# A change to a kernel

A Trainium2 kernel in Tile for eight cores. Each change is traced through the code before it is run; then its result is given, and at the end why.

## The inputs

From the reference program:

~~~python
kernel_name = 'mk_adaln_d1_jaxref_r8_d61b3a'
_drawn_inputs = setup_float32
def setup_float32(seed: int=0):
    np.random.seed(seed)
    _w = jnp.asarray
    def _L0_attn_setup():
        import jax, jax.numpy as jnp
        import numpy as np
        INFTY_APPROX = 1e+30
        ROTARY_BASE = 10000.0
        ATTN_SCALE = 1.0 / 128.0
        def rope(x):
            T, D = (x.shape[-2], x.shape[-1])
            half = D // 2
            pos = jnp.arange(T, dtype=jnp.float32)[:, None]
            freqs = jnp.power(ROTARY_BASE, -jnp.arange(half, dtype=jnp.float32) / half)[None, :]
            rad = pos * freqs
            cos = jnp.cos(rad).astype(x.dtype)
            sin = jnp.sin(rad).astype(x.dtype)
            even, odd = jnp.split(x, 2, axis=-1)
            r_even = even * cos - odd * sin
            r_odd = even * sin + odd * cos
            return jnp.concatenate([r_even, r_odd], axis=-1)
        key = jax.random.key(0)
        ks = jax.random.split(key, 5)
        B, T, M, H, D = (2, 256, 256, 16, 128)
        stddev = M ** (-0.5)
        return {'x': jax.random.normal(ks[0], (B, T, M), dtype=jnp.float32), 'wq': stddev * jax.random.normal(ks[1], (M, H, D), dtype=jnp.float32), 'wk': stddev * jax.random.normal(ks[2], (M, H, D), dtype=jnp.float32), 'wv': stddev * jax.random.normal(ks[3], (M, H, D), dtype=jnp.float32), 'wo': stddev * jax.random.normal(ks[4], (H, D, M), dtype=jnp.float32)}
    _L0_attn_in = _L0_attn_setup()
    def _L0_ffn_setup():
        import jax, jax.numpy as jnp
        import numpy as np
        B, S, H, E, K, I = (2, 128, 256, 32, 8, 96)
        key = jax.random.key(0)
        ks = jax.random.split(key, 5)
        scaled = lambda k, shp, fan: jax.random.normal(k, shp, jnp.float32) * fan ** (-0.5)
        return {'hidden_states': jax.random.normal(ks[0], (B, S, H), jnp.float32), 'router_w': scaled(ks[1], (E, H), H), 'w_gate': scaled(ks[2], (E, H, I), H), 'w_up': scaled(ks[3], (E, H, I), H), 'w_down': scaled(ks[4], (E, I, H), I)}
    _L0_ffn_in = _L0_ffn_setup()
    _L0_c = _w((lambda *s: np.random.randn(*s).astype(np.float32) * 0.05)(4, 256))
    _L0_wmod = _w((lambda *s: np.random.randn(*s).astype(np.float32) * 0.05)(256, 6 * 256) * 256 ** (-0.5))
    _d = {'L0_attn_x': _L0_attn_in['x'], 'L0_attn_wq': _L0_attn_in['wq'], 'L0_attn_wk': _L0_attn_in['wk'], 'L0_attn_wv': _L0_attn_in['wv'], 'L0_attn_wo': _L0_attn_in['wo'], 'L0_ffn_router_w': _L0_ffn_in['router_w'], 'L0_ffn_w_gate': _L0_ffn_in['w_gate'], 'L0_ffn_w_up': _L0_ffn_in['w_up'], 'L0_ffn_w_down': _L0_ffn_in['w_down'], 'L0_c': _L0_c, 'L0_wmod': _L0_wmod}
    _x0 = _d['L0_attn_x']
    _d['L0_attn_x'] = jax.random.normal(jax.random.fold_in(jax.random.key(0), 1), (4, 512, 256), dtype=_x0.dtype)
    del _x0
    return _d
def setup_float32(seed=0):
    import zlib
    import numpy as np
    out = dict(_drawn_inputs(seed))
    spreads = {}
    factors = {'L0_attn_wq': 7.871, 'L0_attn_wk': 7.798}
    for name, (base, spread) in spreads.items():
        noise = np.random.default_rng([zlib.crc32(name.encode()), seed]).standard_normal(out[name].shape)
        drawn = base * np.exp(spread * noise) if base else spread * noise
        out[name] = jnp.asarray(drawn.astype(out[name].dtype))
    for name, factor in factors.items():
        out[name] = (out[name] * factor).astype(out[name].dtype)
    return out
def setup_inputs():
    return {k: jnp.asarray(v).astype(jnp.bfloat16) for k, v in setup_float32(0).items()}
~~~

## The kernel

This version passes the check below.

~~~python
import numpy as np
import ml_dtypes
import concourse.bass as bass
import concourse.tile as tile
from concourse import mybir
from concourse.libnrt import (
    PhysicalAddress,
    get_dma_mask_from_physical,
    logical_to_physical_core_id,
)
BF = mybir.dt.bfloat16
F32 = mybir.dt.float32
AF = mybir.ActivationFunctionType
OP = mybir.AluOpType
ENG = mybir.EngineType
T, M, D, HL = 512, 256, 128, 8
E, I = 32, 96
NT = E * I // 128
def input_shard_spec():
    ab = ("core_a", "core_b")
    return {
        "L0_attn_x": (ab, None, None),
        "L0_attn_wq": (None, "hbm", None),
        "L0_attn_wk": (None, "hbm", None),
        "L0_attn_wv": (None, "hbm", None),
        "L0_attn_wo": ("hbm", None, None),
        "L0_c": (ab, None),
    }
def rope_tables():
    half = D // 2
    pos = np.arange(T, dtype=np.float32)[None, :]
    fr = np.power(np.float32(10000.0), -np.arange(half, dtype=np.float32) / half)[:, None]
    rad = pos * fr
    c, s = np.cos(rad), np.sin(rad)
    return np.concatenate([c, c], 0), np.concatenate([-s, s], 0)
def peer(arm, rank):
    lg = arm.logical - arm.logical % 8 + rank
    ph = logical_to_physical_core_id(lg, arm.node_id_4, trn_type="TRN2")
    return ph, PhysicalAddress.from_phys(ph)
def pick(mask, taken, n):
    free = mask & ~taken
    bits = [e for e in range(16) if free >> e & 1][:n]
    assert len(bits) == n, (hex(mask), hex(taken))
    return sum(1 << e for e in bits)
def kernel(tc, ins, outs):
    nc = tc.nc
    out = outs[0]
    x, wq, wk, wv = (ins["L0_attn_" + k] for k in ("x", "wq", "wk", "wv"))
    wo = ins["L0_attn_wo"]
    c, wmod, rw = ins["L0_c"], ins["L0_wmod"], ins["L0_ffn_router_w"]
    wg, wu, wd = (ins["L0_ffn_w_" + k] for k in ("gate", "up", "down"))
    cos_np, sin_np = rope_tables()
    cs_dram = nc.inline_tensor(np.stack([cos_np, sin_np], 1).astype(ml_dtypes.bfloat16), "rope_cs")
    id_dram = nc.inline_tensor(np.eye(128).astype(ml_dtypes.bfloat16), "ident_bf")
    wdr_t = [nc.dram_tensor(f"w_bounce{g}", [E, 128], BF) for g in range(2)]
    with (
        tc.sbuf_pool(name="const", bufs=1) as cp,
        tc.sbuf_pool(name="work", bufs=2) as wp,
        tc.sbuf_pool(name="deep", bufs=3) as dp,
        tc.psum_pool(name="ps", bufs=1) as pp,
    ):
        def bank(name, dtype=F32):
            n = 2 if name in ("a", "s", "o") else 1
            return pp.tile([128, 512 if dtype == F32 else 1024], dtype, name=name, bufs=n)
        x_sb = cp.tile([128, 4, M], BF, name="x_sb")
        c_sb = cp.tile([128, 2], BF, name="c_sb")
        wm_sb = cp.tile([128, 2, 6 * M], BF, name="wm_sb")
        ident = cp.tile([128, 128], BF, name="ident")
        wqk_sb = cp.tile([128, 2, 2, HL * D], BF, name="wqk_sb")
        wv_sb = cp.tile([128, 2, HL * D], BF, name="wv_sb")
        cs_sb = cp.tile([128, 2, T], BF, name="cs_sb")
        wo_sb = cp.tile([128, HL, M], BF, name="wo_sb")
        xo_sb = cp.tile([128, 2, M], BF, name="xo_sb")
        rw_sb = cp.tile([32, M], BF, name="rw_sb")
        wg_sb = cp.tile([128, 2, E * I], BF, name="wg_sb")
        wu_sb = cp.tile([128, 2, E * I], BF, name="wu_sb")
        wd_sb = cp.tile([128, NT, M], BF, name="wd_sb")
        xr = x[0, :, :].rearrange("(t p) m -> p t m", p=128)
        wmr = wmod[:, :].rearrange("(k p) n -> p k n", p=128)
        wqr = [w[:, :, :].rearrange("(k p) h d -> p k (h d)", p=128) for w in (wq, wk)]
        wvr = wv[:, :, :].rearrange("(k p) h d -> p k (h d)", p=128)
        wdr = wd[:, :, :].rearrange("e i m -> (e i) m").rearrange("(t p) m -> p t m", p=128)
        def load_wqk(h0, h1):
            for i in range(2):
                nc.sync.dma_start(wqk_sb[:, i, :, h0 * D:h1 * D], wqr[i][:, :, h0 * D:h1 * D])
        def load_expert_in(*pieces):
            for piece in pieces:
                g, which, k = piece // 4, piece // 2 % 2, piece % 2
                w, w_sb = ((wg, wg_sb), (wu, wu_sb))[which]
                nc.sync.dma_start(
                    w_sb[:, k, :].rearrange("p (e i) -> p e i", e=E)[:, g * 8:(g + 1) * 8, :],
                    w[g * 8:(g + 1) * 8, k * 128:(k + 1) * 128, :].rearrange("e p i -> p e i"),
                )
        def late_loads(h):
            if h == 0:
                load_wqk(4, 6)
            elif h == 1:
                load_wqk(6, 8)
                nc.sync.dma_start(wo_sb[:], wo[:, :, :].rearrange("h d m -> d h m"))
            elif h == 2:
                hbm = nc.sync.partition_id() % 2
                for g in range(2):
                    nc.sync.dma_start(xo_sb[:, g, :], x[0, bass.ds(hbm * 128 + g * 256, 128), :])
                nc.sync.dma_start(rw_sb[:], rw[:, :])
                load_expert_in(0)
            elif h < 5:
                load_expert_in(h - 2)
            elif h < 7:
                load_expert_in(2 * h - 7, 2 * h - 6)
            else:
                load_expert_in(*range(7, 12))
        with tc.manual_schedule(engines={ENG.PE, ENG.Activation, ENG.DVE, ENG.Pool, ENG.SP}):
            nc.scalar.preload_act_table_set("natural_log_exp_and_others")
            nc.sync.dma_start(x_sb[:, 0:2, :], xr[:, 0:2, :])
            nc.sync.dma_start(x_sb[:, 2:4, :], xr[:, 2:4, :])
            nc.sync.dma_start(c_sb[:], c[0, :].rearrange("(k p) -> p k", p=128))
            nc.sync.dma_start(wm_sb[:, :, 0:512], wmr[:, :, 0:512])
            nc.sync.dma_start(ident[:], id_dram[:, :])
            load_wqk(0, 2)
            nc.sync.dma_start(cs_sb[:], cs_dram[:, :, :])
            nc.sync.dma_start(wv_sb[:, :, 0:512], wvr[:, :, 0:512])
            load_wqk(2, 4)
            nc.sync.dma_start(wm_sb[:, :, 512:], wmr[:, :, 512:])
            nc.sync.dma_start(wv_sb[:, :, 512:], wvr[:, :, 512:])
            ones = cp.tile([128, 512], BF, name="ones")
            zeros = cp.tile([128, 128], BF, name="zeros")
            eps = cp.tile([128, 1], F32, name="eps")
            v_sb = cp.tile([128, 4, HL, 132], BF, name="v_sb")
            nc.vector.memset(zeros[:], 0.0)
            nc.vector.memset(ones[:], 1.0)
            nc.vector.memset(eps[:], 1e-5)
            og, og2 = [cp.tile([128, 2, M], BF, name=n) for n in ("og", "og2")]
            gout, gout2 = [cp.tile([128, 2, 8, M], BF, name=n) for n in ("gout", "gout2")]
            part, part2 = [cp.tile([128, 4, M], BF, name=n) for n in ("part", "part2")]
            flags = cp.tile([128, 8, 16], BF, name="flags")
            nc.gpsimd.memset(v_sb[:, :, :, 128:129], 1.0)
            nc.gpsimd.memset(gout[:], 0.0)
            nc.gpsimd.memset(gout2[:], 0.0)
            nc.gpsimd.memset(flags[:], 0.0)
            hv = nc.vector.partition_id() % 2
            with tc.collective(replica_groups=[list(range(8))], shared_outs=[og[:], gout[:], og2[:], gout2[:], flags[:]], sems=9) as cc:
                wacc = [bank("w0"), bank("w1")]
                def clear_wacc(stop):
                    for w in wacc:
                        nc.tensor.matmul(w[:], zeros[:], ones[:], start=True, stop=stop)
                for i in range(5):
                    clear_wacc(i < 4)
                def norm_scale(mv, rs):
                    nc.scalar.activation(rs, mv, AF.Ln, bias=eps[:])
                    nc.scalar.activation(rs, rs, AF.Exp, scale=-0.5)
                sc = cp.tile([128, 2], BF, name="sc")
                ce = cp.tile([128, 2], F32, name="ce")
                st1 = cp.tile([128, 4, 6], F32, name="st1")
                mv1 = cp.tile([128, 4, 2], F32, name="mv1")
                rs1 = cp.tile([128, 4], F32, name="rs1")
                xn = cp.tile([128, 4, M], BF, name="xn")
                modT = cp.tile([128, 8], F32, name="modT")
                hT = cp.tile([128, 2, T], BF, name="hT")
                nc.scalar.activation(ce[:], c_sb[:], AF.Exp, scale=-1.0)
                for g in range(2):
                    gs = slice(2 * g, 2 * g + 2)
                    for t in (2 * g, 2 * g + 1):
                        nc.vector.bn_stats(st1[:, t, :], x_sb[:, t, :])
                        if t == 2:
                            nc.vector.tensor_scalar_add(ce[:], ce[:], 1.0)
                    if g:
                        nc.vector.reciprocal(ce[:], ce[:])
                    for t in (2 * g, 2 * g + 1):
                        nc.vector.bn_aggr(mv1[:, t, :], st1[:, t, :])
                    norm_scale(mv1[:, gs, 1], rs1[:, gs])
                nc.vector.tensor_mul(sc[:], c_sb[:], ce[:])
                mps = bank("a")
                tps = [bank("s", BF) for k in range(2)]
                def keep_warm(n):
                    ps = bank("o")
                    for i in range(n):
                        nc.tensor.matmul(ps[:, 0:512], zeros[:], ones[:], start=True, stop=True)
                for g in range(2):
                    for t in (2 * g, 2 * g + 1):
                        nc.vector.tensor_scalar(xn[:, t, :], x_sb[:, t, :], mv1[:, t, 0:1], rs1[:, t:t + 1],
                                                OP.subtract, OP.mult)
                        for k in range(2):
                            nc.tensor.transpose(tps[k][:, t * 128:(t + 1) * 128],
                                                xn[:, t, k * 128:(k + 1) * 128], ident[:])
                    if g == 0:
                        for j, ch in enumerate((0, 1, 2, 3)):
                            for k in range(2):
                                nc.tensor.matmul(mps[:, j:j + 1], wm_sb[:, k, ch * 128:(ch + 1) * 128],
                                                 sc[:, k:k + 1], start=(k == 0), stop=(k == 1))
                    keep_warm(1 if g == 0 else 4)
                nc.vector.tensor_copy(modT[:, 0:2], mps[:, 0:2])
                nc.vector.tensor_scalar_add(modT[:, 2:4], mps[:, 2:4], 1.0)
                nc.vector.tensor_scalar(hT[:, 0, :], tps[0][:, 0:T], modT[:, 2:3], modT[:, 0:1],
                                        OP.mult, OP.add)
                nc.scalar.activation(hT[:, 1, :], tps[1][:, 0:T], AF.Identity, scale=modT[:, 3:4],
                                     bias=modT[:, 1:2])
                gab = cp.tile([128, 2, M], BF, name="gab")
                rwT = cp.tile([128, 2, E], BF, name="rwT")
                def second_modulation():
                    gps = bank("a")
                    gc = cp.tile([128, 4], F32, name="gc")
                    gs = cp.tile([128, 4], F32, name="gs")
                    dg = cp.tile([128, 4, 128], BF, name="dg")
                    for j, ch in enumerate((4, 5, 10, 11)):
                        for k in range(2):
                            nc.tensor.matmul(gps[:, j:j + 1], wm_sb[:, k, ch * 128:(ch + 1) * 128],
                                             sc[:, k:k + 1], start=(k == 0), stop=(k == 1))
                    nc.vector.tensor_copy(gc[:], gps[:, 0:4])
                    nc.vector.tensor_scalar(gs[:], gc[:], 0.0, 2.0, OP.is_ge, OP.mult)
                    nc.vector.tensor_scalar_sub(gs[:], gs[:], 1.0)
                    nc.vector.tensor_mul(gc[:], gs[:], gc[:])
                    nc.vector.scalar_tensor_tensor(gc[:], gc[:], 0.25, gs[:], OP.max, OP.mult)
                    for j in range(4):
                        nc.vector.tensor_scalar_mul(dg[:, j, :], ident[:], gc[:, j:j + 1])
                    return dg
                def spread_gates(dg):
                    gps2 = bank("a")
                    nc.tensor.matmul(gps2[:], ones[:, 0:128], dg[:].rearrange("p j n -> p (j n)"),
                                     start=True, stop=True)
                    nc.scalar.copy(gab[:].rearrange("p a m -> p (a m)"), gps2[:])
                def router_setup():
                    mps2 = bank("a")
                    for j, ch in enumerate((6, 7, 8, 9)):
                        for k in range(2):
                            nc.tensor.matmul(mps2[:, j:j + 1], wm_sb[:, k, ch * 128:(ch + 1) * 128],
                                             sc[:, k:k + 1], start=(k == 0), stop=(k == 1))
                    nc.vector.tensor_copy(modT[:, 4:6], mps2[:, 0:2])
                    nc.vector.tensor_scalar_add(modT[:, 6:8], mps2[:, 2:4], 1.0)
                    rps = bank("a", BF)
                    for k in range(2):
                        nc.tensor.transpose(rps[:, k * E:(k + 1) * E], rw_sb[:, k * 128:(k + 1) * 128],
                                            ident[0:32, 0:32])
                    nc.vector.tensor_copy(rwT[:].rearrange("p k e -> p (k e)"), rps[:, 0:2 * E])
                qkt, qst = {}, {}
                pss = {}
                def proj_mm(h, i, slot=None):
                    ps = pss["J", h if slot is None else slot, i] = bank("a")
                    for k in range(2):
                        nc.tensor.matmul(ps[:], wqk_sb[:, i, k, bass.ds(h * 128, 128)], hT[:, k, :],
                                         start=(k == 0), stop=(k == 1))
                def proj(h, i, slot=None):
                    proj_mm(h, i, slot)
                    proj_out(h, i, slot)
                def proj_out(h, i, slot=None):
                    slot = h if slot is None else slot
                    if i == 0:
                        qkt[slot] = wp.tile([128, 2, T], BF, name="qk", bufs=3)
                    nc.scalar.copy(qkt[slot][:, i, :], pss.pop(("J", slot, i))[:])
                    if i == 1:
                        qs = qst[slot] = wp.tile([128, 2, T], BF, name="qs", bufs=3)
                        nc.sync.dma_start(qs[0:64, :, :], qkt[slot][64:128, :, :])
                        nc.sync.dma_start(qs[64:128, :, :], qkt[slot][0:64, :, :])
                def rope(h, whole=False):
                    qk, qs = qkt.pop(h), qst.pop(h)
                    qr = wp.tile([128, 2, T], BF, name="qr", bufs=7)
                    t2 = wp.tile([128, 2, T], BF, name="t2")
                    cb, sb = (cs_sb[:, i, :].unsqueeze(1).to_broadcast([128, 2, T]) for i in range(2))
                    nc.vector.tensor_mul(qr[:], qk[:], cb)
                    nc.vector.tensor_mul(t2[:], qs[:], sb)
                    if whole:
                        nc.vector.tensor_add(qr[:], qr[:], t2[:])
                    else:
                        nc.vector.tensor_add(qr[:, 1, :], qr[:, 1, :], t2[:, 1, :])
                    return qr, t2
                def rope_end(qr, t2):
                    nc.gpsimd.tensor_add(qr[:, 0, :], qr[:, 0, :], t2[:, 0, :])
                def values(n, ts):
                    for t in ts:
                        ps = bank("s")
                        for k in range(2):
                            nc.tensor.matmul(ps[:], hT[:, k, t * 128:(t + 1) * 128],
                                             wv_sb[:, k, n * 512:(n + 1) * 512],
                                             start=(k == 0), stop=(k == 1))
                        dst = v_sb[:, t, n * 4:(n + 1) * 4, 0:128]
                        src = ps[:].rearrange("p (h d) -> p h d", h=4)
                        if t % 2 and n == 0:
                            nc.vector.tensor_copy(dst, src)
                        else:
                            nc.scalar.copy(dst, src)
                pts, ons, oTs, qrs = {}, {}, {}, {}
                def score(h, part):
                    s = pss["S", h, part] = bank("s")
                    q, k = qrs[h][0][:, 0, :], qrs[h][0][:, 1, :]
                    for i, (j, t0, t1) in enumerate((((0, 0, 2), (1, 1, 2)), ((0, 2, 4), (1, 2, 4)),
                                                     ((2, 2, 4), (3, 3, 4)))[part]):
                        n = (t1 - t0) * 128
                        nc.tensor.matmul(s[:, i * 256:i * 256 + n], k[:, j * 128:(j + 1) * 128],
                                         q[:, t0 * 128:t1 * 128], start=True, stop=True)
                def expo(h, part):
                    g = part > 0
                    if (h, g) not in pts:
                        pts[h, g] = wp.tile([128, 1024 if g else 512], BF, name=f"pT{int(g)}", bufs=6)
                    n, o = (512 if part == 1 else 384), (512 if part == 2 else 0)
                    nc.scalar.activation(pts[h, g][:, o:o + n], pss.pop(("S", h, part))[:, 0:n], AF.Exp,
                                         scale=1.0 / 128)
                def causal(h, part):
                    o = 512 if part == 2 else 0
                    a = pts[h, part > 0][:, o:o + 512].rearrange("p (a b) -> p a b", a=2)[:, :, 0:128]
                    nc.gpsimd.affine_select(a, a, [[0, 2], [1, 128]], OP.is_ge, 0.0, base=0,
                                            channel_multiplier=-1)
                rall = cp.tile([128, HL, 4], F32, name="rall")
                def attend(h, g):
                    pT = pts.pop((h, g))
                    ps = pss["P", h, g] = bank("o")
                    for t in range(2):
                        for j in range(2 * g + t + 1):
                            b = j * 256 + (t - (j % 2 if j // 2 == g else 0)) * 128
                            nc.tensor.matmul(ps[:, t * 129:(t + 1) * 129], pT[:, b:b + 128],
                                             v_sb[:, j, h, 0:129], start=(j == 0), stop=(j == 2 * g + t))
                def normalize(h, g):
                    on = ons[h, g] = wp.tile([128, 2, D], BF, name="on", bufs=4)
                    v = pss.pop(("P", h, g))[:, 0:258].rearrange("p (t c) -> p t c", c=129)
                    r = rall[:, h, 2 * g:2 * g + 2]
                    nc.vector.reciprocal(r, v[:, :, 128])
                    nc.vector.tensor_mul(on[:], v[:, :, 0:D], r.unsqueeze(2).to_broadcast([128, 2, D]))
                def flip(halves):
                    ps = pss["F", halves] = bank("a", BF)
                    for i, hg in enumerate(halves):
                        on = ons.pop(hg)
                        for t in range(2):
                            nc.tensor.transpose(ps[:, (2 * i + t) * 128:(2 * i + t + 1) * 128], on[:, t, :], ident[:])
                def flip_out(copy, halves):
                    ps = pss.pop(("F", halves))
                    oT = wp.tile([128, T], BF, name="oT", bufs=5)
                    for i, hg in enumerate(halves):
                        oTs[hg] = oT[:, i * 256:(i + 1) * 256]
                    n = 256 * len(halves)
                    copy(oT[:, 0:n], ps[:, 0:n])
                left = [HL, HL]
                def project_out(h, g):
                    oT = oTs.pop((h, g))
                    left[g] -= 1
                    for t in range(2):
                        nc.tensor.matmul(wacc[g][:, t * M:(t + 1) * M], oT[:, t * 128:(t + 1) * 128],
                                         wo_sb[:, h, :], start=False, stop=(left[g] == 0 and t == 1))
                def drain(copy, g, part):
                    copy(part[:, 2 * g:2 * g + 2, :].rearrange("p t m -> p (t m)"), wacc[g][:])
                def scale_wo(n):
                    ws = wo_sb[:, 2 * n:2 * n + 2, :]
                    nc.gpsimd.tensor_mul(ws, ws, gab[:, 0, :].unsqueeze(1).to_broadcast([128, 2, M]))
                LO, HI = 1e-25, 1e-24
                cnt16 = cp.tile([128, 16], BF, name="cnt16")
                def sums_in_range():
                    gd = cp.tile([128, HL * 4], F32, name="gd")
                    cnt = cp.tile([128, 1], F32, name="cnt")
                    rv = rall[:].rearrange("p h t -> p (h t)")
                    nc.vector.tensor_scalar(gd[:], rv, LO, None, OP.is_gt)
                    nc.vector.scalar_tensor_tensor(gd[:], rv, HI, gd[:], OP.is_lt, OP.mult, accum_out=cnt[:])
                    nc.vector.tensor_copy(cnt16[:], cnt[:].to_broadcast([128, 16]))
                def load_count():
                    cnt = cp.tile([128, 1], F32, name="cntall")
                    cnb = cp.tile([128, 1], BF, name="cntallb")
                    cnti = cp.tile([1, 1], mybir.dt.int32, name="cnti")
                    nc.vector.reduce_sum(cnt[:], flags[:, :, 0], mybir.AxisListType.X)
                    nc.vector.tensor_copy(cnb[:], cnt[:])
                    ps = bank("s")
                    nc.tensor.matmul(ps[0:1, 0:1], cnb[:], ones[:, 0:1], start=True, stop=True)
                    nc.vector.tensor_copy(cnti[:], ps[0:1, 0:1])
                    return nc.values_load(cnti[0:1, 0:1], min_val=0, max_val=128 * HL * 32)
                def exact_attention():
                    neg = cp.tile([128, 128], BF, name="neg")
                    nc.gpsimd.memset(neg[:], 0.0)
                    nc.gpsimd.affine_select(neg[:], neg[:], [[-1, 128]], OP.is_ge, -1.28e32, base=0,
                                            channel_multiplier=1)
                    wacc[:] = [bank("w0"), bank("w1")]
                    clear_wacc(False)
                    vf = v_sb[:].rearrange("p j h c -> p j (h c)")
                    wf = wo_sb[:].rearrange("p h m -> p (h m)")
                    with tc.For_i(0, HL, 1) as h:
                        for i in range(2):
                            proj(h, i, -1)
                        qr, t2 = rope(-1)
                        rope_end(qr, t2)
                        ob = bank("o")
                        for t in range(4):
                            n = (t + 1) * 128
                            s = bank("s")
                            nc.tensor.matmul(s[:, 0:n], qr[:, 0, t * 128:n], qr[:, 1, 0:n], start=True, stop=False)
                            nc.tensor.matmul(s[:, t * 128:n], ident[:], neg[:], start=False, stop=True)
                            mx = wp.tile([128, 3], F32, name="mx")
                            p = wp.tile([128, T], BF, name="px")
                            nc.vector.reduce_max(mx[:, 0:1], s[:, 0:n], mybir.AxisListType.X)
                            nc.vector.tensor_scalar_mul(mx[:, 0:1], mx[:, 0:1], -1.0 / 128)
                            nc.scalar.activation(p[:, 0:n], s[:, 0:n], AF.Exp, scale=1.0 / 128,
                                                 bias=mx[:, 0:1], accum_out=mx[:, 1:2])
                            nc.vector.reciprocal(mx[:, 2:3], mx[:, 1:2])
                            nc.vector.tensor_scalar_mul(p[:, 0:n], p[:, 0:n], mx[:, 2:3])
                            ft = bank("a", BF)
                            for j in range(t + 1):
                                nc.tensor.transpose(ft[:, j * 128:(j + 1) * 128], p[:, j * 128:(j + 1) * 128],
                                                    ident[:])
                            pf = wp.tile([128, T], BF, name="pf")
                            nc.scalar.copy(pf[:, 0:n], ft[:, 0:n])
                            for j in range(t + 1):
                                nc.tensor.matmul(ob[:, t * 128:n], vf[:, j, bass.ds(h * 132, D)],
                                                 pf[:, j * 128:(j + 1) * 128], start=(j == 0), stop=(j == t))
                        oT = wp.tile([128, T], BF, name="oT", bufs=5)
                        nc.scalar.copy(oT[:], ob[:])
                        for t in range(4):
                            nc.tensor.matmul(wacc[t // 2][:, (t % 2) * M:(t % 2 + 1) * M],
                                             oT[:, t * 128:(t + 1) * 128], wf[:, bass.ds(h * M, M)],
                                             start=False, stop=False)
                    for w in wacc:
                        nc.tensor.matmul(w[:], zeros[:], ones[:], start=False, stop=True)
                def send_part(g, part, og, sem):
                    for arm in tc.SwitchCoreId([ENG.Pool], n=512):
                        r = arm.logical % 8
                        ph, pa = peer(arm, r ^ 1)
                        m = pick(get_dma_mask_from_physical(arm.pa.phys, ph), 0, 16)
                        cc.remote_dma_fused([bass.RemoteDMATransfer(
                            dma_engine_mask=m,
                            srcs=[part[:, 2 * g + (r ^ 1) % 2, :]],
                            dsts=[bass.Dst(og[:, g, :], rid=pa.rid, pnc=pa.pnc, write_sem=sem.sem)],
                            alu_op=bass.HOSTGEN_ALU_COPY)])
                x1 = cp.tile([128, 2, M], F32, name="x1")
                xn2 = cp.tile([128, 2, M], BF, name="xn2")
                h2T = cp.tile([128, 2, 256], BF, name="h2T")
                st2 = cp.tile([128, 2, 6], F32, name="st2")
                mv2 = cp.tile([128, 2, 2], F32, name="mv2")
                rs2 = cp.tile([128, 2], F32, name="rs2")
                mhalf = cp.tile([128, 1], F32, name="mhalf")
                nc.gpsimd.memset(mhalf[:], -0.5)
                def own_part(g, part):
                    nc.vector.tensor_add(x1[:, g, :], xo_sb[:, g, :],
                                         part[:, bass.ds(hv + 2 * g, 1), :].rearrange("p o m -> p (o m)"))
                def add_stats(g, og):
                    nc.vector.tensor_add(x1[:, g, :], x1[:, g, :], og[:, g, :])
                    nc.vector.bn_stats(st2[:, g, :], x1[:, g, :])
                    nc.vector.bn_aggr(mv2[:, g, :], st2[:, g, :])
                def inv_std(g):
                    nc.gpsimd.tensor_scalar_add(rs2[:, g:g + 1], mv2[:, g, 1:2], 1e-5)
                    nc.gpsimd.tensor_tensor(rs2[:, g:g + 1], rs2[:, g:g + 1], mhalf[:], OP.pow)
                def center(g):
                    nc.vector.tensor_scalar(xn2[:, g, :], x1[:, g, :], mv2[:, g, 0:1], rs2[:, g:g + 1],
                                            OP.subtract, OP.mult)
                def hT_flip(g):
                    tp = pss["H", g] = bank("a", BF)
                    for k in range(2):
                        nc.tensor.transpose(tp[:, k * 128:(k + 1) * 128], xn2[:, g, k * 128:(k + 1) * 128], ident[:])
                def hT_out(g):
                    tp, ns = pss.pop(("H", g)), slice(g * 128, (g + 1) * 128)
                    for k in range(2):
                        nc.vector.tensor_scalar(h2T[:, k, ns], tp[:, k * 128:(k + 1) * 128], modT[:, 6 + k:7 + k],
                                                modT[:, 4 + k:5 + k], OP.mult, OP.add)
                lg = cp.tile([128, 2, E], F32, name="lg")
                m8 = cp.tile([128, 2, 8], F32, name="m8")
                ngm = cp.tile([128, 2], F32, name="ngm")
                ex = cp.tile([128, 2, E], F32, name="ex")
                mr = cp.tile([128, 2, E], F32, name="mr")
                sm = cp.tile([128, 2], F32, name="sm")
                wgt = cp.tile([128, 2, E], BF, name="wgt")
                wT = cp.tile([32, 2, 128], BF, name="wT")
                wbc = [cp.tile([128, 3, 8, 128], BF, name=f"wbc{g}") for g in range(2)]
                def logits(t):
                    lps = pss["U", t] = bank("a")
                    for k in range(2):
                        nc.tensor.matmul(lps[:, 0:E], h2T[:, k, t * 128:(t + 1) * 128],
                                         rwT[:, k, :], start=(k == 0), stop=(k == 1))
                def top8(t):
                    nc.vector.tensor_copy(lg[:, t, :], pss.pop(("U", t))[:, 0:E])
                    nc.vector.max(m8[:, t, :], lg[:, t, :])
                    nc.vector.tensor_scalar_mul(ngm[:, t:t + 1], m8[:, t, 0:1], -1.0)
                def route_exp(t):
                    nc.scalar.activation(ex[:, t, :], lg[:, t, :], AF.Exp, bias=ngm[:, t:t + 1])
                    nc.scalar.preload_act_table_set("silu_and_others")
                def route_weights(t):
                    nc.vector.match_replace(mr[:, t, :], m8[:, t, :], lg[:, t, :], -3e38)
                    nc.vector.scalar_tensor_tensor(ex[:, t, :], mr[:, t, :], -2.9e38, ex[:, t, :], OP.is_lt,
                                                   OP.mult, accum_out=sm[:, t:t + 1])
                    nc.vector.reciprocal(sm[:, t:t + 1], sm[:, t:t + 1])
                    nc.vector.tensor_scalar_mul(wgt[:, t, :].rearrange("p (z g) -> p g z", z=4),
                                                ex[:, t, :].rearrange("p (g z) -> p g z", z=4), sm[:, t:t + 1])
                def weights_flip(g):
                    wps = pss["B", g] = bank("a", BF)
                    nc.tensor.transpose(wps[0:32, 0:128], wgt[:, g, :], ident[:])
                def spread_weights(g):
                    nc.vector.tensor_copy(wT[:, g, :], pss.pop(("B", g))[0:32, 0:128])
                    nc.sync.dma_start(wdr_t[g][:, :], wT[:, g, :])
                    for (tt, p0, p1, e0) in ((0, 0, 96, 0), (0, 96, 128, 1), (1, 0, 64, 1), (1, 64, 128, 2),
                                             (2, 0, 32, 2), (2, 32, 128, 3)):
                        nc.sync.dma_start(wbc[g][p0:p1, tt, :, :],
                                          wdr_t[g][e0 * 8:(e0 + 1) * 8, :].partition_broadcast(p1 - p0))
                y = cp.tile([128, 2, M], BF, name="y")
                y2 = cp.tile([128, 2, M], BF, name="y2")
                hm = [[cp.tile([128, 512], BF, name=f"hm{g}_{i}") for i in range(6)] for g in range(2)]
                turn = [0]
                def gate_up(h, i):
                    names = (("s", "s"), ("o", "o"), ("w0", "w1"))[turn[0] % 3]
                    turn[0] += 1
                    gu = pss["Q", h, i] = [bank(n) for n in names]
                    for w_sb, ps in zip((wg_sb, wu_sb), gu):
                        for j in range(4):
                            col = (3 * (4 * (i // 3) + j) + i % 3) * 128
                            for k in range(2):
                                nc.tensor.matmul(ps[:, j * 128:(j + 1) * 128], w_sb[:, k, col:col + 128],
                                                 h2T[:, k, h * 128:(h + 1) * 128], start=(k == 0), stop=(k == 1))
                def silu(h, i):
                    sg = pss["Y", h, i] = dp.tile([128, 512], BF, name="sg")
                    nc.scalar.activation(sg[:], pss["Q", h, i][0][:], AF.Silu)
                def gate(h, i):
                    nc.vector.tensor_mul(hm[h][i][:], pss.pop(("Y", h, i))[:], pss.pop(("Q", h, i))[1][:])
                def weigh(h, i):
                    nc.vector.tensor_mul(hm[h][i][:], hm[h][i][:],
                                         wbc[h][:, i % 3, 4 * (i // 3):4 * (i // 3) + 4, :].rearrange("p j n -> p (j n)"))
                def down(h, i):
                    if i == 0:
                        pss["D", h] = bank("a")
                    for j in range(4):
                        nc.tensor.matmul(pss["D", h][:, 0:M], hm[h][i][:, j * 128:(j + 1) * 128],
                                         wd_sb[:, 3 * (4 * (i // 3) + j) + i % 3, :],
                                         start=(i == 0 and j == 0), stop=(i == 5 and j == 3))
                def result(g, y):
                    tmp = wp.tile([128, M], F32, name="ytmp")
                    nc.vector.tensor_mul(tmp[:], pss.pop(("D", g))[:, 0:M], gab[:, 1, :])
                    nc.vector.tensor_add(y[:, g, :], tmp[:], x1[:, g, :])
                def send_out(g, y, gout, sem, waits):
                    for arm in tc.SwitchCoreId([ENG.Pool], n=512):
                        r = arm.logical % 8
                        ph, pa = peer(arm, 0)
                        m = pick(get_dma_mask_from_physical(arm.pa.phys, ph), 0, 8)
                        cc.remote_dma_fused([bass.RemoteDMATransfer(
                            dma_engine_mask=m,
                            srcs=[y[:, g, :]],
                            dsts=[bass.Dst(gout[:, g, r, :], rid=pa.rid, pnc=pa.pnc, write_sem=sem(r // 4).sem)],
                            alu_op=bass.HOSTGEN_ALU_COPY)])
                        if r == 0:
                            for arrived, inc, dst in waits:
                                cc.wait_inc(arrived, inc, acquire=[dst])
                def store(g, gout):
                    for b in range(4):
                        nc.sync.dma_start(
                            out[b, g * 256:(g + 1) * 256, :].rearrange("(r p) m -> p r m", p=128),
                            gout[:, g, 2 * b:2 * b + 2, :],
                        )
                for i in range(2):
                    proj(0, i)
                late_loads(0)
                values(0, (0, 1))
                proj(1, 0)
                values(0, (2,))
                dg = second_modulation()
                proj(1, 1)
                late_loads(1)
                values(0, (3,))
                qrs[0] = rope(0, True)
                values(1, (0,))
                spread_gates(dg)
                proj(2, 0)
                values(1, (1,))
                proj(2, 1)
                late_loads(2)
                values(1, (2, 3))
                qrs[1] = rope(1, True)
                def send_half(g):
                    send_part(g, part, og, cc.sems[g])
                    cc.wait_inc(cc.sems[g], 16, acquire=[og[:, g, :]])
                    if g == 0:
                        nc.gpsimd.memset(wg_sb[0:1, 0, 24 * I:24 * I + 1], 0.0)
                        load_expert_in(*range(12, 16))
                    else:
                        cc.remote_dma_broadcast_einops(flags[:], cnt16[:], remote_sem=cc.sems[6],
                                                       repeat="R p f -> S p R f")
                        cc.wait_inc(cc.sems[6], 16, acquire=[flags[:]])
                def add_stats_load(g):
                    add_stats(g, og)
                    if g == 1:
                        nc.vector.tensor_copy(wd_sb[0:1, 0, 0:1], x1[0:1, 1, 0:1])
                        for n in range(2):
                            nc.sync.dma_start(wd_sb[:, n * 12:(n + 1) * 12, :], wdr[:, n * 12:(n + 1) * 12, :])
                def project_in_out(h, i):
                    proj_out(h, i)
                    if i == 1:
                        late_loads(h)
                def rope_start(h):
                    qrs[h] = rope(h)
                def send_result(g):
                    sems = cc.sems[2 + 2 * g:4 + 2 * g]
                    send_out(g, y, gout, lambda b: sems[b],
                             [(sems[b], 32, gout[:, g, 4 * b:4 * b + 4, :]) for b in range(2)])
                    store(g, gout)
                def flip_copy(*halves):
                    flip_out(nc.vector.tensor_copy if (HL - 1, 1) in halves else nc.scalar.copy, halves)
                steps = {
                    "J": proj_mm, "JE": project_in_out, "R": rope_start, "E": lambda h: rope_end(*qrs[h]),
                    "S": score, "X": expo, "L": causal, "P": attend, "N": normalize,
                    "F": lambda *halves: flip(halves), "Z": flip_copy, "W": project_out, "G": scale_wo,
                    "RS": router_setup, "CN": sums_in_range,
                    "DR": lambda g: drain(nc.scalar.copy, g, part), "SD": send_half,
                    "OP": lambda g: own_part(g, part), "NA": add_stats_load, "NB": inv_std, "NC": center,
                    "H": hT_flip, "HE": hT_out, "U": logits, "UA": top8, "UX": route_exp, "UB": route_weights,
                    "B": weights_flip, "BE": spread_weights,
                    "Q": gate_up, "Y": silu, "M": gate, "C": weigh, "D": down,
                    "FA": lambda g: result(g, y), "FS": send_result,
                }
                order = (
                    "R2 J30 G0 J31 JE30 S02 G1 JE31 J40 X02 J41 JE40 E2 S12 JE41 S00 J50 X12 J51 L02 JE50 L12 S10 "
                    "JE51 G2 R3 X00 X10 J60 L00 L10 J61 JE60 R4 E3 S01 JE61 J70 X01 J71 G3 JE70 R5 S11 S20 JE71 P01 "
                    "E4 X11 P00 RS X20 S30 N00 S22 X30 E5 R6 X22 S40 X40 S32 L20 X32 S50 L30 X50 S42 R7 L40 X42 S52 "
                    "E6 X52 S21 X21 S31 L50 N01 X31 S60 E7 X60 P11 P10 N11 F0001 L60 S70 L22 Z0001 S62 N10 P20 L32 "
                    "X70 W00 N20 L42 X62 P30 L70 F1011 N30 P40 L52 Z1011 F20 S72 L62 N40 P50 Z20 F30 X72 W10 N50 P60 "
                    "Z30 F40 L72 W20 N60 Z40 P70 F50 W30 N70 Z50 F60 W40 Z60 F70 W50 Z70 W60 W70 S41 DR0 S51 P21 "
                    "X41 SD0 OP0 P31 X51 N21 S61 N31 S71 X61 P41 X71 P51 N41 F21 F31 N51 W01 Z21 Z31 P61 NA0 P71 F41 "
                    "F51 W11 Z41 N61 Z51 W21 NB0 W31 N71 F61 W41 Z61 W51 NC0 F71 W61 CN H0 Z71 HE0 W71 DR1 U0 Q00 "
                    "UA0 SD1 OP1 UX0 Q01 UB0 Y00 B0 Q02 BE0 Y01 M00 Y02 M01 Q03 NA1 Q04 Y03 M02 NB1 M03 Q05 Y04 NC1 "
                    "M04 H1 Y05 HE1 M05 U1 Q10 UA1 UX1 Q11 C00 C01 C02 Q12 C03 Y10 UB1 C04 B1 BE1 C05 D00 Y11 M10 D01 "
                    "Y12 M11 Q13 M12 Q14 Y13 M13 Q15 Y14 M14 D02 Y15 D03 M15 D04 D05 C10 C11 D10 C12 D11 C13 C14 D12 "
                    "C15 FA0 D13 D14 FS0 D15 FA1 FS1 "
                )
                for word in order.split():
                    kind = word.rstrip("0123456789")
                    args = [int(d) for d in word[len(kind):]]
                    if kind in "FZ":
                        args = list(zip(args[0::2], args[1::2]))
                    steps[kind](*args)
                in_range = load_count()
                with tc.If(in_range < 128 * HL * 32, preferred_fallthrough_block=False):
                    exact_attention()
                    for g in range(2):
                        drain(nc.scalar.copy, g, part2)
                        send_part(g, part2, og2, cc.sems[7])
                    cc.wait_inc(cc.sems[7], 32, acquire=[og2[:]])
                    for g in range(2):
                        own_part(g, part2)
                        add_stats(g, og2)
                        for step in (inv_std, center, hT_flip, hT_out, logits, top8, route_exp, route_weights,
                                     weights_flip, spread_weights):
                            step(g)
                        for i in range(6):
                            for step in (gate_up, silu, gate, weigh, down):
                                step(g, i)
                        result(g, y2)
                        send_out(g, y2, gout2, lambda b: cc.sems[8], [(cc.sems[8], 128, gout2[:])] if g else [])
                    for g in range(2):
                        store(g, gout2)
~~~

## The check

Each version is built for the chip and then run in the instruction-level simulator with its race detector on. The run must end, and the outputs must be finite and agree with the reference within bounds. A version can fail by a data race, a semaphore race, a deadlock, NaN or inf, wrong values, a read of memory that it has not written, or a refusal by the build. The simulator fills memory that was never written with NaN and refuses most reads of bytes that still belong to an earlier tile. Tile gives a tile its slot at its first write; tiles of one tag take their slots in the order in which the code first writes them, while other ready work may be reordered; a deadlock over slots is found when the kernel is built.

## Change 1, to the kernel above

~~~diff
--- before.py
+++ after.py
@@ -98,9 +98,6 @@
                 load_wqk(6, 8)
                 nc.sync.dma_start(wo_sb[:], wo[:, :, :].rearrange("h d m -> d h m"))
             elif h == 2:
-                hbm = nc.sync.partition_id() % 2
-                for g in range(2):
-                    nc.sync.dma_start(xo_sb[:, g, :], x[0, bass.ds(hbm * 128 + g * 256, 128), :])
                 nc.sync.dma_start(rw_sb[:], rw[:, :])
                 load_expert_in(0)
             elif h < 5:
@@ -108,6 +105,9 @@
             elif h < 7:
                 load_expert_in(2 * h - 7, 2 * h - 6)
             else:
+                hbm = nc.sync.partition_id() % 2
+                for g in range(2):
+                    nc.sync.dma_start(xo_sb[:, g, :], x[0, bass.ds(hbm * 128 + g * 256, 128), :])
                 load_expert_in(*range(7, 12))
         with tc.manual_schedule(engines={ENG.PE, ENG.Activation, ENG.DVE, ENG.Pool, ENG.SP}):
             nc.scalar.preload_act_table_set("natural_log_exp_and_others")
@@ -244,15 +244,15 @@
                 def proj_out(h, i, slot=None):
                     slot = h if slot is None else slot
                     if i == 0:
-                        qkt[slot] = wp.tile([128, 2, T], BF, name="qk", bufs=3)
+                        qkt[slot] = wp.tile([128, 2, T], BF, name="qk", bufs=4)
                     nc.scalar.copy(qkt[slot][:, i, :], pss.pop(("J", slot, i))[:])
                     if i == 1:
-                        qs = qst[slot] = wp.tile([128, 2, T], BF, name="qs", bufs=3)
+                        qs = qst[slot] = wp.tile([128, 2, T], BF, name="qs", bufs=4)
                         nc.sync.dma_start(qs[0:64, :, :], qkt[slot][64:128, :, :])
                         nc.sync.dma_start(qs[64:128, :, :], qkt[slot][0:64, :, :])
                 def rope(h, whole=False):
                     qk, qs = qkt.pop(h), qst.pop(h)
-                    qr = wp.tile([128, 2, T], BF, name="qr", bufs=7)
+                    qr = wp.tile([128, 2, T], BF, name="qr", bufs=5)
                     t2 = wp.tile([128, 2, T], BF, name="t2")
                     cb, sb = (cs_sb[:, i, :].unsqueeze(1).to_broadcast([128, 2, T]) for i in range(2))
                     nc.vector.tensor_mul(qr[:], qk[:], cb)
@@ -289,7 +289,7 @@
                 def expo(h, part):
                     g = part > 0
                     if (h, g) not in pts:
-                        pts[h, g] = wp.tile([128, 1024 if g else 512], BF, name=f"pT{int(g)}", bufs=6)
+                        pts[h, g] = wp.tile([128, 1024 if g else 512], BF, name=f"pT{int(g)}", bufs=6 if g else 3)
                     n, o = (512 if part == 1 else 384), (512 if part == 2 else 0)
                     nc.scalar.activation(pts[h, g][:, o:o + n], pss.pop(("S", h, part))[:, 0:n], AF.Exp,
                                          scale=1.0 / 128)
@@ -308,7 +308,7 @@
                             nc.tensor.matmul(ps[:, t * 129:(t + 1) * 129], pT[:, b:b + 128],
                                              v_sb[:, j, h, 0:129], start=(j == 0), stop=(j == 2 * g + t))
                 def normalize(h, g):
-                    on = ons[h, g] = wp.tile([128, 2, D], BF, name="on", bufs=4)
+                    on = ons[h, g] = wp.tile([128, 2, D], BF, name="on", bufs=6)
                     v = pss.pop(("P", h, g))[:, 0:258].rearrange("p (t c) -> p t c", c=129)
                     r = rall[:, h, 2 * g:2 * g + 2]
                     nc.vector.reciprocal(r, v[:, :, 128])
@@ -321,7 +321,7 @@
                             nc.tensor.transpose(ps[:, (2 * i + t) * 128:(2 * i + t + 1) * 128], on[:, t, :], ident[:])
                 def flip_out(copy, halves):
                     ps = pss.pop(("F", halves))
-                    oT = wp.tile([128, T], BF, name="oT", bufs=5)
+                    oT = wp.tile([128, T], BF, name="oT", bufs=4)
                     for i, hg in enumerate(halves):
                         oTs[hg] = oT[:, i * 256:(i + 1) * 256]
                     n = 256 * len(halves)
@@ -337,7 +337,7 @@
                     copy(part[:, 2 * g:2 * g + 2, :].rearrange("p t m -> p (t m)"), wacc[g][:])
                 def scale_wo(n):
                     ws = wo_sb[:, 2 * n:2 * n + 2, :]
-                    nc.gpsimd.tensor_mul(ws, ws, gab[:, 0, :].unsqueeze(1).to_broadcast([128, 2, M]))
+                    nc.vector.tensor_mul(ws, ws, gab[:, 0, :].unsqueeze(1).to_broadcast([128, 2, M]))
                 LO, HI = 1e-25, 1e-24
                 cnt16 = cp.tile([128, 16], BF, name="cnt16")
                 def sums_in_range():
@@ -394,7 +394,7 @@
                             for j in range(t + 1):
                                 nc.tensor.matmul(ob[:, t * 128:n], vf[:, j, bass.ds(h * 132, D)],
                                                  pf[:, j * 128:(j + 1) * 128], start=(j == 0), stop=(j == t))
-                        oT = wp.tile([128, T], BF, name="oT", bufs=5)
+                        oT = wp.tile([128, T], BF, name="oT", bufs=4)
                         nc.scalar.copy(oT[:], ob[:])
                         for t in range(4):
                             nc.tensor.matmul(wacc[t // 2][:, (t % 2) * M:(t % 2 + 1) * M],
@@ -572,7 +572,7 @@
                     if i == 1:
                         late_loads(h)
                 def rope_start(h):
-                    qrs[h] = rope(h)
+                    qrs[h] = rope(h, h in ())
                 def send_result(g):
                     sems = cc.sems[2 + 2 * g:4 + 2 * g]
                     send_out(g, y, gout, lambda b: sems[b],
@@ -593,18 +593,18 @@
                     "FA": lambda g: result(g, y), "FS": send_result,
                 }
                 order = (
-                    "R2 J30 G0 J31 JE30 S02 G1 JE31 J40 X02 J41 JE40 E2 S12 JE41 S00 J50 X12 J51 L02 JE50 L12 S10 "
-                    "JE51 G2 R3 X00 X10 J60 L00 L10 J61 JE60 R4 E3 S01 JE61 J70 X01 J71 G3 JE70 R5 S11 S20 JE71 P01 "
-                    "E4 X11 P00 RS X20 S30 N00 S22 X30 E5 R6 X22 S40 X40 S32 L20 X32 S50 L30 X50 S42 R7 L40 X42 S52 "
-                    "E6 X52 S21 X21 S31 L50 N01 X31 S60 E7 X60 P11 P10 N11 F0001 L60 S70 L22 Z0001 S62 N10 P20 L32 "
-                    "X70 W00 N20 L42 X62 P30 L70 F1011 N30 P40 L52 Z1011 F20 S72 L62 N40 P50 Z20 F30 X72 W10 N50 P60 "
-                    "Z30 F40 L72 W20 N60 Z40 P70 F50 W30 N70 Z50 F60 W40 Z60 F70 W50 Z70 W60 W70 S41 DR0 S51 P21 "
-                    "X41 SD0 OP0 P31 X51 N21 S61 N31 S71 X61 P41 X71 P51 N41 F21 F31 N51 W01 Z21 Z31 P61 NA0 P71 F41 "
-                    "F51 W11 Z41 N61 Z51 W21 NB0 W31 N71 F61 W41 Z61 W51 NC0 F71 W61 CN H0 Z71 HE0 W71 DR1 U0 Q00 "
-                    "UA0 SD1 OP1 UX0 Q01 UB0 Y00 B0 Q02 BE0 Y01 M00 Y02 M01 Q03 NA1 Q04 Y03 M02 NB1 M03 Q05 Y04 NC1 "
-                    "M04 H1 Y05 HE1 M05 U1 Q10 UA1 UX1 Q11 C00 C01 C02 Q12 C03 Y10 UB1 C04 B1 BE1 C05 D00 Y11 M10 D01 "
-                    "Y12 M11 Q13 M12 Q14 Y13 M13 Q15 Y14 M14 D02 Y15 D03 M15 D04 D05 C10 C11 D10 C12 D11 C13 C14 D12 "
-                    "C15 FA0 D13 D14 FS0 D15 FA1 FS1 "
+                    "J30 J31 JE30 S02 JE31 S00 J40 R2 X02 J41 X00 L02 JE40 S01 L00 S10 JE41 J50 G0 E2 X01 G1 J51 JE50 "
+                    "G2 P01 G3 JE51 S20 N01 P00 X10 J60 X20 N00 L10 J61 JE60 L20 R3 P10 JE61 J70 J71 JE70 P20 R4 JE71 "
+                    "E3 F0001 S12 Z0001 S22 RS X12 W00 X22 W01 R5 L12 S30 S32 E4 X30 X32 S11 S21 X11 L30 N10 E5 X21 "
+                    "S40 R6 P30 X40 F10 S42 Z10 S31 L40 X42 W10 L22 X31 S50 L32 R7 X50 S52 E6 X52 S41 X41 S51 L50 N20 "
+                    "X51 S60 E7 X60 N30 P40 S62 S61 N40 X62 L60 P50 X61 L42 N50 S70 P60 L52 X70 S72 N60 L62 P11 X72 "
+                    "L70 S71 N11 L72 P21 X71 F20 N21 P70 Z20 F30 Z30 F40 N70 W20 Z40 F50 W30 Z50 F60 W40 Z60 F70 "
+                    "W50 Z70 W60 W70 P31 DR0 P41 N31 SD0 F11 F21 OP0 Z11 P51 Z21 N41 F31 W11 Z31 N51 P61 F41 P71 "
+                    "N61 Z41 F51 W21 N71 Z51 F61 W31 Z61 NA0 W41 F71 W51 W61 Z71 NB0 CN W71 DR1 NC0 SD1 OP1 H0 "
+                    "HE0 U0 Q00 UA0 UX0 Q01 UB0 Y00 B0 Q02 NA1 Y01 BE0 M00 NB1 Y02 M01 Q03 NC1 M02 H1 Y03 Q04 HE1 M03 "
+                    "U1 Q05 Y04 UA1 M04 Q10 Y05 UX1 M05 Q11 Q12 Y10 UB1 C00 B1 BE1 D00 C01 C02 D01 Y11 C03 M10 D02 "
+                    "Y12 D03 M11 Q13 M12 C04 C05 Q14 Y13 M13 Q15 Y14 M14 D04 Y15 D05 M15 FA0 C10 FS0 C11 D10 C12 D11 "
+                    "C13 C14 D12 C15 D13 D14 D15 FA1 FS1 "
                 )
                 for word in order.split():
                     kind = word.rstrip("0123456789")
~~~

### Trace

1. Hunks, in diff order.
 - `late_loads`: the `xo_sb` loads (and SP's `partition_id`) move from `h == 2` to `h == 7`.
 - `proj_out`: tags `qk` and `qs` go from 3 to 4 slots.
 - `rope`: tag `qr` goes from 7 to 5.
 - `expo`: `pT0` goes from 6 to 3; `pT1` stays 6.
 - `normalize`: `on` goes from 4 to 6.
 - `flip_out` and `exact_attention`: `oT` goes from 5 to 4.
 - `scale_wo`: Pool multiply becomes a DVE multiply on `wo_sb`.
 - `rope_start`: passes `h in ()`.
 - `order`: rewritten. It touches PSUM tags a, s, o, w0, w1, all work tags, and the places of SD, NA, BE.

2. `xo_sb`: who reads it before the load? Only `own_part` does, at OP0. `late_loads(7)` is called from JE71, far ahead of OP0. The row index `hbm * 128 + g * 256` is unchanged. The loads wait on no other engine's work, so SP cannot stall on them for that. `rw_sb` still loads in the prologue, before RS. Closed.

3. Method for slots: the engines take instructions in the order of the text. If every release stands before the allocation that needs it, each wait points backward and no cycle can form.

4. `qk`, 4 slots. Prologue ropes free 0 and 1. JE30 gives {2,3}. R2 comes before JE40: {3,4}. JE50 gives {3,4,5}, JE60 gives {3,4,5,6}: exactly four. JE70 needs one released: the text is "JE60 L20 R3 P10 JE61 J70 J71 JE70", and R3 reads tile 3 last. `qs` allocates at JEh1: JE61 gives {3,4,5,6} less R3's tile, so three; JE71 follows R4. Closed.

5. `qr`, 5 slots: 0 to 4 have each taken one after R4. R5 needs head 0 finished: S02, S00, S01 all stand before it. R6 needs head 1 finished: S10, S12, and S11 in "S11 S21 X11 L30 N10 E5 X21 S40 R6". R7 needs head 2 finished: S20, S22, S21 precede it. `t2`, 2 slots: R4 follows E2, R5 follows E3, R6 follows E4, R7 follows E5. Closed.

6. `pT0`, now 3 slots. X00 is freed by P00, just before X10. X10 and X20 are freed by P10 and P20 before X30. P30 precedes X40. X40, X50, X60 make three. X70 follows P40, P50, P60. The tightest point holds.

7. `pT1`, 6 slots. X02 opens head 0, P01 frees it. X12, X22, X32, X42, X52, X62 open six. X72 is a seventh: does a release come first? "S72 N60 L62 P11 X72" puts P11, the last reader of head 1, ahead. Closed.

8. `on`, 6 slots. 01 and 00 leave with F0001, 10 with F10. Then N20, N30, N40, N50, N60, N11 fill six. N21 stands in "X71 F20 N21", after F20. N70 follows F30 and F40. N31 follows F50, F60, F70. Later at most three live. `oT`, 4 slots: Z20, Z30, then W20 before Z40, W30 before Z50; later Z21, Z31, Z41 is three, W21 comes before Z51, W31 before Z61. Never more than three. Closed.

9. Data before use. Both masks and exponentials must precede each attend. P01: X02, L02, X01 are earlier. P00: X00, L00. P10: L10. P20: L20. P30: L30. P40: L40. P11: X12, L12, X11. P21: X22, L22 and X21. P31: L32, X31. P41: L42, X41. P51, P61 and P71 follow L52/X51, L62/X61, L72/X71. All 24 S, 24 X, 16 L, 16 P and 16 N words appear once.

10. Scores need the finished q: S20 follows E2, S30 follows E3, S40 follows E4, S50 follows E5, S60 follows E6, S70 follows E7. Heads 0 and 1 use `rope(h, True)`. `h in ()` is False, which matches the former default.

11. Tag a, 2 banks: each J pair drains with its JE pair before the next head's second J; J30, J31 then JE30, JE31 before J40; J40, J41, then JE40, JE41, J50. F0001 comes after JE71. F11 and F21 are both open, then Z11, Z21 close them before F31. RS runs with none open. H, U, B close singly. D0 stays open from D00, after BE1. D10 comes after FA0. Closed.

12. Tag s: S02, S00 then X02, X00; S01, S10, X01, S20, X10, X20. S42 and S31 are both open until X42 and X31, then S50. S62, S61, X62, X61, S70. Never three. Tag o: P10 and P20 stay open long; is P30 a third? N10 stands before P30, leaving {20,30}; N20 and N30 precede P40. P31, P41, N31, P51, N41, N51, P61, P71 reach two at most. Closed.

13. w0 and w1: W00 to W70 are eight for g=0 before DR0, and W01, W11 to W71 are eight for g=1 before DR1, so `left[g] == 0` falls on the last of each. Both banks had `clear_wacc` with start, and nothing else starts in them before DR0 and DR1. The Trainium skill's PSUM page says a start clears only its own bank's bits, so W01 running early beside w0 is harmless.

14. FFN banks in threes: Q02 takes w0/w1 after DR1. Q03 follows M00, Q04 follows M01, Q05 follows M02, Q10 follows M03, Q11 follows M04, Q12 follows M05, Q13 follows M10, Q14 follows M11, Q15 follows M12. `sg`, 3 slots: two live at most. Every D follows its C, every C its M and BE.

15. `scale_wo` on DVE: bf16 SBUF operands, both inputs starting at partition 0, so the quadrant hazard does not arise. `gab` is written in `spread_gates`, `wo_sb` in `late_loads(1)`, both earlier. G0 to G3 all precede W00. No PSUM operand is involved.

16. Pool stops at `cc.wait_inc` in SD0. Does any L or E lie after it, needed by the send? L72 and E7 are earlier; only NB0 and SD1 follow, and NB0 needs NA0, which needs this wait. CN (after N71) precedes SD1. OP0 precedes NA0, OP1 precedes NA1.

17. NA1 now precedes BE0, so the `wd_sb` DMAs sit before the `w_bounce0` DMAs on SP. They wait on the peer's SD1, which needs nothing of BE0 on any core. FS0 on rank 0 blocks Pool until all send; only FS1 follows there, and BE1 is already issued. Closed.

18. Space: qk and qs add 2 KiB each, on adds 1 KiB; qr drops 4 KiB, pT0 3 KiB, oT 1 KiB. Net is 3 KiB less.

19. Weighing: no fault found. The riskiest access is X72 taking the seventh `pT1` tile, closed by "P11 X72"; the next is X60 filling all three `pT0` slots, closed by P40 to P60 before X70. The forecast is a pass.

Verdict before the run: it passes the check (chance of passing: 93 in 100).

### Result

The version passed the check.

## Why change 1 passed

A near version deadlocked:

~~~text
concourse.bass_interp.DeadlockException: Deadlock detected!
Tile on_697 (needed by I-699, InstTensorTensor from kernel.py::315) is waiting for a slot of tag 'on' (without tag= or offset=, a tile's tag is its name) of pool 'work' (bufs=4); all of that tag's slots are held by on_646, on_656, on_669, on_681.
Tile o_719 (needed by I-720, InstMatmult from kernel.py::308) is waiting for a slot of tag 'o' (without tag= or offset=, a tile's tag is its name) of pool 'ps' (bufs=2); all of that tag's slots are held by o_687, o_701.
If the tiles on a line above must be live at the same time, raise bufs= for their tag or give some of them another tag.
[cut]
~~~

From that version to this one (the hunks that bear on the fault; 4 others are left out):

~~~diff
--- before.py
+++ after.py
@@ -309,5 +309,5 @@
                                              v_sb[:, j, h, 0:129], start=(j == 0), stop=(j == 2 * g + t))
                 def normalize(h, g):
-                    on = ons[h, g] = wp.tile([128, 2, D], BF, name="on", bufs=4)
+                    on = ons[h, g] = wp.tile([128, 2, D], BF, name="on", bufs=6)
                     v = pss.pop(("P", h, g))[:, 0:258].rearrange("p (t c) -> p t c", c=129)
                     r = rall[:, h, 2 * g:2 * g + 2]
~~~

The place that could most easily break is the `on` ring. The new `order` flips late: "N20", "N30", "N40", "N50", "N60" and "N11" are all written before "F20", the first flip of any of them. That makes six live tiles, and `bufs=6` in `normalize` holds exactly them. "N21" comes after "F20", and "N70" comes after "F30 F40".

The near version has `bufs=4`, and it deadlocked. Its `order` is not printed, but the tile numbers in its message fit this one from "N20" to "P21". Its message lists four held `on` tiles (likely heads 20, 30, 40, 50) and a fifth waiting, likely "N60". It also lists `o_719` waiting while both `o` banks are held. These are likely P60, which only N60 drains, and P11, whose N11 is queued behind N60 on DVE. The waiting tile is then P21.

"F20" stands behind P21 on the tensor queue, so P21 waits for N60, N60 for F20, and F20 for P21. The rule comes from the code and the message: within each engine's order, a slot's last reader must not stand behind work that needs that slot's next tile.

The smaller `pT0`, `qr` and `oT` rings survive because the text puts each needed release first, for `pT0` "P40", "P50", "P60" before "X70". The same holds for `pT1`, whose six slots are unchanged: "P11" stands before "X72".

On a chip. No chip run of this version is shown, and a pass in the simulator leaves that open.

The trace in hindsight. The forecast was right. Step 8 decided it: six `on` tiles fill the ring, then "F20" precedes "N21"; the recount agrees. Steps 4 to 7 and the net 3 KiB of step 18 also recount.

Step 16 is false in "Pool stops at cc.wait_inc in SD0": the call only announces a count and holds no engine; later accesses of `og` wait. Its "only NB0 and SD1 follow" is false too: NB1, FS0 and FS1 also follow on Pool.

Step 17 is false in "FS0 on rank 0 blocks Pool until all send": the `wait_inc` there holds no engine, and the `store` DMAs reading `gout` wait for that count.

The pass settles the ring counts for this build.

To carry over. When a reordered step list delays the readers of a pool tag, count the live tiles at each allocation against `bufs`, and check that the release does not sit behind the waiting work on another engine's queue.
